# A change to a kernel

A Trainium2 kernel in raw Bass. Each change is traced through the code before it is run; then its result is given, and at the end why.

## The inputs

From the reference program:

~~~python
kernel_name = 'mk_decoder_preln_d1_seqx_r4_7cb0f6'
~~~

The reference program's inputs, by name, type and shape:

~~~text
x: float32 [2, 1024, 256]
ctx_768: float32 [2, 77, 192]
L0_attn_Wq: float32 [256, 256]
L0_attn_bq: float32 [256]
L0_attn_Wk: float32 [256, 256]
L0_attn_bk: float32 [256]
L0_attn_Wv: float32 [256, 256]
L0_attn_bv: float32 [256]
L0_attn_Wo: float32 [256, 256]
L0_attn_bo: float32 [256]
L0_attn_Wrf: float32 [1, 16, 16, 64]
L0_xattn_Wq: float32 [256, 256]
L0_xattn_bq: float32 [256]
L0_xattn_Wk: float32 [192, 256]
L0_xattn_bk: float32 [256]
L0_xattn_Wv: float32 [192, 256]
L0_xattn_bv: float32 [256]
L0_xattn_Wo: float32 [256, 256]
L0_xattn_bo: float32 [256]
L0_ffn_w_q: float32 [256, 512]
L0_ffn_w_k: float32 [256, 512]
L0_ffn_w_gate: float32 [256, 64]
L0_ffn_value_experts: float32 [8, 8, 256, 64]
L0_ffn_output_experts: float32 [8, 8, 64, 256]
~~~

## The kernel

This version passes the check below. Parts that the changes do not touch are left out, as marked.

~~~python
import concourse.bass as bass
from concourse import mybir
from contextlib import ExitStack
def decoder_layer(nc: bass.Bass, d, out: bass.AP):
    fp32 = mybir.dt.float32
    fp32r = mybir.dt.float32r
    bf16 = mybir.dt.bfloat16
    u32 = mybir.dt.uint32
    ALU = mybir.AluOpType
    ACT = mybir.ActivationFunctionType
    AX = mybir.AxisListType
    ACROSS_MAX = bass.bass_isa.ReduceOp.max
    P = 128
    B, S, D = d["x"].shape
    TT = S // P
    CH = 512
    NC = S // CH
    TC = CH // P
    DA = D // P
    HALF = P // 2
    H1, HD1, NF = 16, 16, 64
    V1W = HD1 + 1
    PAIRS1 = H1 // 2
    WIN = 3 * 2 * V1W
    EPS_LN = 1e-5
    H2, HD2 = 8, 32
    DCP, SKV = d["ctxT"].shape[0], d["ctxT"].shape[2] // B
# ... lines 28 to 38 left out
    HK = H3 * HD3
    G = H3 * E3
    BLOCKS = [(c, j) for c in range(NC) for j in range(TC * (c + 1))]
    NB = len(BLOCKS)
    NEP = E3 * PAIRS3
    RING = 8
    LAG = 2
    SLOTS = 2
    AHEAD = 3
    ctx = ExitStack()
    with ctx:
        def sb(name, shape, dt=fp32):
            return ctx.enter_context(nc.sbuf_tensor(name, shape, dt))
        X = sb("X", [P, B, TT, D])
        WkT, WqT, WvT, WoT = (sb(n, [P, DA, D]) for n in ("WkT", "WqT", "WvT", "WoT"))
        W0 = sb("W0", [P, DA, H1 // DA * NF])
        W2q, W2o = sb("W2q", [P, DA, D]), sb("W2o", [P, DA, D])
        Wg = sb("Wg", [P, DA, 96])
        W3q, W3k = sb("W3q", [P, DA, HK]), sb("W3k", [P, DA, HK])
        expert = sb("expert", [P, 4 * D])
        expert_hi, expert_lo = (sb(n, [P, SLOTS, 4 * D], fp32r) for n in ("expert_hi", "expert_lo"))
        wide_hi, wide_lo = (sb(n, [P, DA, S], fp32r) for n in ("wide_hi", "wide_lo"))
        cols = sb("cols", [P, 8])
        rows = sb("rows", [P, 3, D])
        const = sb("const", [P, 2 * P + 96 + G + E3])
        ident = const[:, 0:P]
        eps_blk = const[:, P:2 * P]
# ... lines 66 to 72 left out
        xT = sb("xT", [P, DA, S])
# ... lines 74 to 78 left out
        rstd = sb("rstd", [P, 2, 1])
        top = sb("top", [P, 2, H1])
        rc = sb("rc", [P, 2, H1])
        N1_at = lambda k: min(max(0, k - 1), PAIRS1 - 3) * 2 * V1W
        REGION = 18008
        region = sb("region", [P, REGION])
        at = [0]
        def view(words):
            v = region[:, at[0]:at[0] + words]
            at[0] += words
            assert at[0] <= REGION, at
            return v
# ... lines 91 to 99 left out
        phi_all = view(2 * H1 * NF)
        phi = phi_all.rearrange("p (i n) -> p i n", i=2)
        kk = phi_all.rearrange("p (a s) -> p a s", a=DA)
        phT = view(2 * H1 * NF).rearrange("p (i n) -> p i n", i=2)
        V1_all = view((TT - 1) * H1 * V1W + (PAIRS1 - 1) * 2 * V1W + WIN)
        V1 = V1_all[:, 0:TT * H1 * V1W].rearrange("p (t h w) -> p t h w", t=TT, h=H1)
        mk_all = view(TT * H1)
        mk = mk_all.rearrange("p (t h) -> p t h", t=TT)
# ... lines 108 to 112 left out
        at[0] = 0
        cx = view(2 * D).rearrange("p (i n) -> p i n", i=2)
        cxT = view(2 * DA * P).rearrange("p (i a s) -> p i a s", i=2, a=DA)
        at[0] = 0
        V3 = view(TT * PAIRS3 * 3 * HD3).rearrange("p (t a k) -> p t a k", t=TT, a=PAIRS3)
        V3_heads = V3.rearrange("p t a (i k) -> p t a i k", i=3)[:, :, :, 0:3:2, :]
        V3_ones = V3[:, :, :, HD3:2 * HD3]
        oT = view(PAIRS3 * S).rearrange("p (a s) -> p a s", a=PAIRS3)
        shared = at[0]
        PT = view(RING * CH).rearrange("p (n s) -> p n s", n=RING)
        after = at[0]
# ... lines 124 to 128 left out
        MO = 4
# ... lines 130 to 139 left out
        ps = ctx.enter_context(nc.psum_tensor("ps", [P, 8, CH], fp32))
        PER = dict(
# ... lines 142 to 155 left out
        )
        sem = {n: ctx.enter_context(nc.semaphore(n)) for n in PER}
        single = ("const_in", "cols_in", "rows_in", "kv_in", "x_first", "x_second", "x_next", "w_a", "w_b", "w_c", "v2_placed", "stored",
                  "cleared", "blocks_clear", "casts", "c2k_ps", "c2v_ps", "c2k_sb", "c2v_sb", "dve_step")
        const_in, cols_in, rows_in, kv_in, x_first, x_second, x_next, w_a, w_b, w_c, v2_placed, stored, \
            cleared, blocks_clear, casts, c2k_ps, c2v_ps, c2k_sb, c2v_sb, dve_step = (
                ctx.enter_context(nc.semaphore(n)) for n in single)
        expert_in = ctx.enter_context(nc.semaphore("expert_in"))
        block = ctx.enter_context(nc.Block())
        def until(eng, name, b, k):
            if b * PER[name] + k > 0:
                eng.wait_ge(sem[name], b * PER[name] + k)
        SETUP = 7
        LOADS_KV, LOADS_A, LOADS_B, LOADS_C = 5, 4, 4, 2
        N1_RUNS = [(0, 1, 0), (1, PAIRS1 - 1, 2 * V1W), (PAIRS1 - 1, PAIRS1, 4 * V1W)]
        PIECES = 2 * E3
        V2_RUNS = [(h, max(h * SKV, c * P), min((h + 1) * SKV, (c + 1) * P), c)
                   for c in range(K2C) for h in range(FIRST2[c], FIRST2[c] + HEADS2[c])]
        NEXT_PIECE_AT = {(q - E3 - 1) * PAIRS3 * NC + 2: q for q in range(E3 + SLOTS, PIECES)}
        OFFSET = (0, 10)
        VALUES_AT = OFFSET[1] + TT + 2
        LAST = VALUES_AT + TT
        GATES_AT, GATE_BANK = (VALUES_AT + 1, VALUES_AT + 4), (6, 5)
        SCORES = [(t, c) for t in range(TT) for c in range(t // TC + 1)]
        SCORES_AT = {3: (0, 1, 2), 4: (3, 4), 5: (5, 6), 6: (7, 8), 7: (9, 10), 8: (11,)}
        MAX_ROW_AT, MASKS_AT = 9, 9
        PROJECT_AT = (3, 5, 7, 10)
        SUM_BANK = (3, 7)
        MAX_BANKS = 3
        max_bank = lambda h, m: ((4, 5, 7) if h == 0 else (0, 1, 2))[m % MAX_BANKS]
        PROJECT_FIRST, SCORES_FIRST = 4 * TT, 5 * TT + 4
        ENDS = [sum(TC * (k + 1) for k in range(c + 1)) for c in range(NC)]
        def due(s, lag):
            return [(a, s - OFFSET[a] - lag) for a in range(2) if 0 <= s - OFFSET[a] - lag < TT]
        def piece_used(eng, b, q):
            if q < E3:
                until(eng, "val_ps", b, (q + 1) * TT)
            else:
                until(eng, "mo_used", b, (q - E3 + 1) * PAIRS3 * NC)
        @block.sync
        def _(sp):
            xv = d["x"].rearrange("b (t p) e -> b p t e", p=P)
            ov = out.rearrange("b (t p) e -> b p t e", p=P)
            sp.dma_start(X[:, 0, 0:TC, :], xv[0, :, 0:TC, :]).then_inc(x_first, 16)
            sp.dma_start(const[:, :], d["const"]).then_inc(const_in, 16)
            sp.dma_start(X[:, 0, TC:TT, :], xv[0, :, TC:TT, :]).then_inc(x_second, 16)
            sp.dma_start(rows[:, :, :], d["rows"]).then_inc(rows_in, 16)
            for w, n in ((W2k, "W2k"), (W2v, "W2v"), (ctxT, "ctxT"), (bv2, "bv2"), (neg_f, "neg_f")):
                sp.dma_start(w, d[n]).then_inc(kv_in, 16)
            sp.dma_start(cols[:, :], d["cols"]).then_inc(cols_in, 16)
            for w, n in ((WkT, "WkT"), (WqT, "WqT"), (WvT, "WvT"), (W0, "W0")):
                sp.dma_start(w[:, :, :], d[n]).then_inc(w_a, 16)
            for w, n in ((WoT, "WoT"), (W2q, "W2q"), (W2o, "W2o"), (Wg, "Wg")):
                sp.dma_start(w[:, :, :], d[n]).then_inc(w_b, 16)
            sp.dma_start(W3q[:, :, :], d["W3q"]).then_inc(w_c, 16)
            sp.dma_start(W3k[:, :, :], d["W3k"]).then_inc(w_c, 16)
            sp.dma_start(X[:, 1, :, :], xv[1]).then_inc(x_next, 16)
            sp.wait_ge(blocks_clear, 2)
            sp.wait_ge(c2v_sb, B)
            for bb in range(B):
                for h, r0, r1, c in V2_RUNS:
                    w0 = (h - FIRST2[c]) * V2W
                    sp.dma_start(vblk[r0 - c * P:r1 - c * P, bb, c, w0:w0 + V2W],
                                 v2[r0 - h * SKV:r1 - h * SKV, bb, h, :]).then_inc(v2_placed, 16)
            for b in range(B):
                for q in range(PIECES):
                    g = b * PIECES + q
                    until(sp, "piece_lo", 0, g)
# ... lines 224 to 226 left out
                for i in range(TC):
                    until(sp, "out_ready", b, i + 1)
                    sp.dma_start(ov[b, :, 2 * i:2 * i + 2, :], X[:, b, 2 * i:2 * i + 2, :]).then_inc(stored, 16)
            sp.wait_ge(stored, B * TC * 16)
        @block.gpsimd
        def _(pool):
            cleared_so_far = [0]
            def clear(what, value):
                pool.memset(what, value).then_inc(cleared, 1)
                cleared_so_far[0] += 1
                pool.wait_ge(cleared, cleared_so_far[0])
            clear(minus_half[:, :], -0.5)
            def piece_low(b, q):
                g = b * PIECES + q
                until(pool, "piece_hi", b, q + 1)
                pool.tensor_tensor(expert_lo[:, g % SLOTS, :], expert[:, :],
                                   expert_hi[:, g % SLOTS, :].bitcast(fp32), ALU.subtract
                                   ).then_inc(sem["piece_lo"], 1)
                until(pool, "piece_lo", b, q + 1)
            def queries_low(b, h):
                i, own = h % 2, HALF * (h % 2)
                until(pool, "qq_ready", b, 2 * h + 1)
                if h >= 2:
                    until(pool, "st_ps", b, (h - 1) * NB)
                pool.tensor_tensor(qx[i][own:own + HALF, :], raw[own:own + HALF, 0, :],
                                   qq[i][own:own + HALF, :].bitcast(fp32), ALU.subtract
                                   ).then_inc(sem["qx_ready"], 1)
                until(pool, "qx_ready", b, h + 1)
            for b in range(B):
                def rstd_of(b, a, t):
                    until(pool, "var_ready", b, a * TT + t + 1)
                    pool.tensor_tensor(rstd[:, t % 2, :], ve[:, t % 2, :], minus_half[:, :],
                                       ALU.pow).then_inc(sem["rstd_ready"], 1)
                    until(pool, "rstd_ready", b, a * TT + t + 1)
                def add_bias(b, a, t):
                    until(pool, "xn_ready", b, a * TT + t + 1)
                    if b + a + t == 0:
                        pool.wait_ge(rows_in, 16)
                    pool.tensor_tensor(X[:, b, t, :], X[:, b, t, :], rows[:, 1 + a, :],
                                       ALU.add).then_inc(sem["bias_added"], 1)
                    until(pool, "bias_added", b, a * TT + t + 1)
                def norm_step(b, a, s):
                    if s < TT:
                        rstd_of(b, a, s)
                    if s and a < 2:
                        add_bias(b, a, s - 1)
# ... lines 273 to 282 left out
                until(pool, "oT_ready", b, 0)
                pool.memset(N1w, 0.0).then_inc(sem["windows_clear"], 1)
                until(pool, "windows_clear", b, 1)
                until(pool, "ak_top_ready", b, 1)
                pool.partition_all_reduce(k_max, ak_top, P, ACROSS_MAX).then_inc(sem["k_max_ready"], 1)
                for q in range(SLOTS):
                    piece_low(b, q)
# ... lines 290 to 320 left out
        def _(act):
            def copy(dst, src, name):
                act.activation(dst, src, ACT.Copy).then_inc(sem[name], 1)
            def norm_evac(b, a, t):
                until(act, "xnT_ps", b, a * TT + t + 1)
                if a == 2:
                    act.activation(wide_hi[:, :, t * P:(t + 1) * P],
                                   ps[:, 7, 0:D].rearrange("p (a s) -> p a s", a=DA), ACT.Copy)
                copy(xT[:, :, t * P:(t + 1) * P],
                     ps[:, 7 if a else 3, 0:D].rearrange("p (a s) -> p a s", a=DA), "xT_ready")
            def biased(dst, n, bank, col, ready, name, b):
                c, half = n // 2, n % 2
                until(act, ready, b, n + 1)
                act.activation(dst[:, half, c * CH:(c + 1) * CH], ps[:, bank + n % 2, :], ACT.Identity,
                               bias=cols[:, col + half:col + half + 1]).then_inc(sem[name], 1)
            def piece_high(b, q):
                g = b * PIECES + q
                act.wait_ge(expert_in, 16 * (g + 1))
                if g >= SLOTS:
                    piece_used(act, (g - SLOTS) // PIECES, (g - SLOTS) % PIECES)
                copy(expert_hi[:, g % SLOTS, :], expert[:, :], "piece_hi")
            for t in range(TT):
                norm_evac(0, 0, t)
            act.wait_ge(cols_in, 16)
            act.wait_ge(blocks_clear, 2)
            act.wait_ge(c2k_ps, 1)
            for bb in range(B):
                for a in range(DA):
                    for h in range(4):
                        r = HD2 * h
                        last = act.activation(kblk[r:r + HD2, bb, a, h * SKV:(h + 1) * SKV],
                                              ps[r:r + HD2, a, bb * SKV:(bb + 1) * SKV], ACT.Identity,
                                              bias=cols[r:r + HD2, 6 + a:7 + a])
                last.then_inc(c2k_sb, 1)
            for b in range(B):
                for n in range(2 * NC):
# ... lines 357 to 359 left out
                for t in range(TT):
                    until(act, "fk_sub", b, t + 1)
                    act.activation(E1[:, t, :], E1[:, t, :], ACT.Exp).then_inc(sem["e_ready"], 1)
                    if t % TC == TC - 1:
                        for n in range(2 * (t // TC), 2 * (t // TC) + 2):
                            biased(kqT, n, 4, 0, "q_ps", "q_sb", b)
                def gates(c):
                    until(act, "gate_ps", b, c + 1)
                    act.activation(g3[:, c * TC:(c + 1) * TC].rearrange("p t h e -> p (t h e)"),
                                   ps[:, GATE_BANK[c], 0:TC * G], ACT.Exp, scale=-1.0).then_inc(sem["gate_exp"], 1)
                for s in range(LAST):
# ... lines 371 to 379 left out
                            act.activation(ak_all, ak_all, ACT.Exp).then_inc(sem["w_ready"], 1)
                    for a, t in due(s, 1):
                        until(act, "fT_ps", b, a * TT + t + 1)
                        if t >= 2:
                            until(act, "num_ps", b, a * TT + t - 1)
                        i = t % 2
                        if a == 0:
# ... lines 387 to 407 left out
                def qk_evac(p, n):
                    i, c = n // NC, n % NC
                    until(act, "qk_ps", b, p * 2 * NC + n + 1)
                    if p and n == 0:
                        until(act, "kst_ready", b, 4 * p)
                        until(act, "qx_ready", b, 2 * p)
                        until(act, "kx_ready", b, 2 * p)
                        until(act, "qq_ready", b, 4 * p)
                    act.activation(raw[:, i, c * CH:(c + 1) * CH], ps[:, 6, :], ACT.Copy,
                                   scale=(SCALE3, 1.0)[i]).then_inc(sem["qk_sb"], 1)
                def split(h, k):
                    i, own, oth = h % 2, HALF * (h % 2), HALF * (1 - h % 2)
                    if k == 0:
                        until(act, "qk_sb", b, (h // 2 + 1) * 2 * NC)
                        if h >= 2:
                            until(act, "st_ps", b, (h - 1) * NB)
                        copy(qq[i][own:own + HALF, :], raw[own:own + HALF, 0, :], "qq_ready")
                    elif k == 1:
                        copy(qq[i][oth:oth + HALF, :], raw[own:own + HALF, 0, :], "qq_ready")
                    else:
                        copy(kx[i][own:own + HALF, :], raw[own:own + HALF, 1, :], "kx_ready")
                def masked_high(m):
                    until(act, "mo_ready", b, m + 1)
                    if m >= MO:
                        until(act, "mo_used", b, m - MO + 1)
                    copy(mo_hi[:, m % MO, :], mo[:, m % MO, :], "mo_hi_ready")
                def evacuate(h, c):
                    own, oth, cs = HALF * (h % 2), HALF * (1 - h % 2), slice(c * CH, (c + 1) * CH)
                    until(act, "av_used", b, h * NB + ENDS[c])
                    if h % 2 == 0 and h:
                        until(act, "oT_ready", b, (h // 2 - 1) * NC + c + 1)
                    copy(oT[own:own + HALF, h // 2, cs], ps[own:own + HALF, SUM_BANK[c], :], "o_sb")
                    copy(rden[own:own + HALF, cs], ps[oth:oth + HALF, SUM_BANK[c], :], "o_sb")
# ... lines 441 to 475 left out
        def _(dve):
            steps = [0]
            def step(ins):
                steps[0] += 1
                ins.then_inc(dve_step, 1)
                dve.wait_ge(dve_step, steps[0])
            def norm_stats(b, a, t):
                i = t % 2
                step(dve.bn_stats(st[:, i, :], X[:, b, t, :]))
                step(dve.bn_aggr(mv[:, i, :], st[:, i, :]))
                dve.tensor_scalar(ve[:, i, :], mv[:, i, 1:2], EPS_LN, None, ALU.add).then_inc(sem["var_ready"], 1)
            def norm_apply(b, a, t):
                i, idx = t % 2, a * TT + t
                x = X[:, b, t, :]
                until(dve, "rstd_ready", b, idx + 1)
                if idx >= 2:
                    until(dve, "xnT_ps", b, idx - 1)
                dve.tensor_scalar(xn[:, i, :], x, mv[:, i, 0:1], rstd[:, i, 0:1],
                                  ALU.subtract, ALU.mult).then_inc(sem["xn_ready"], 1)
            dve.memset(kblk[:, :, :, :], 0.0).then_inc(blocks_clear, 1)
            dve.memset(vblk[:, :, :, :], 0.0).then_inc(blocks_clear, 1)
            dve.wait_ge(x_first, 16)
            for t in range(TT):
# ... lines 499 to 504 left out
            dve.wait_ge(const_in, 16)
            dve.wait_ge(kv_in, 16 * LOADS_KV)
            dve.tensor_copy(ident_b[:, :], ident).then_inc(casts, 1)
            dve.tensor_copy(neg[:, :, :], neg_f).then_inc(casts, 1)
            step(dve.memset(v2[:, :, :, HD2:V2W], 1.0))
            for bb in range(B):
                dve.wait_ge(c2v_ps, bb + 1)
                dve.tensor_tensor(v2[:, bb, :, 0:HD2],
                                  ps[0:SKV, 6 + bb, 0:D].rearrange("p (h k) -> p h k", h=H2),
                                  bv2[0:SKV].rearrange("p (h k) -> p h k", h=H2),
                                  ALU.add).then_inc(c2v_sb, 1)
            for b in range(B):
                step(dve.memset(V1_all, 1.0))
                for t in range(TT):
                    until(dve, "v_ps", b, t + 1)
                    dve.tensor_tensor(V1[:, t, :, 0:HD1],
                                      ps[:, 4 + t % 2, 0:D].rearrange("p (h k) -> p h k", h=H1),
                                      rows[:, 0, :].rearrange("p (h k) -> p h k", h=H1),
                                      ALU.add).then_inc(sem["v_sb"], 1)
                for t in range(TT):
                    f = ps[:, 2 - 2 * (t % 2):4 - 2 * (t % 2), :].rearrange("p a (h f) -> p (a h) f", f=NF)
                    until(dve, "fk_ps", b, t + 1)
                    step(dve.tensor_reduce(mk[:, t, :], f, AX.X, ALU.max))
                    if b == 0 and t == 0:
                        dve.wait_ge(v2_placed, 16 * B * len(V2_RUNS))
                    dve.tensor_tensor(E1[:, t, :].rearrange("p (h f) -> p h f", f=NF), f,
                                      mk[:, t, :].unsqueeze(2).broadcast_to([P, H1, NF]),
                                      ALU.subtract).then_inc(sem["fk_sub"], 1)
                until(dve, "kk_ps", b, 1)
                step(dve.scalar_tensor_tensor(ak_all, ps[:, 6, 0:TT * H1], -0.5, mk_all, ALU.mult, ALU.add))
                dve.tensor_reduce(ak_top, ak.rearrange("p t h -> p h t"), AX.X, ALU.max
                                  ).then_inc(sem["ak_top_ready"], 1)
# ... lines 537 to 553 left out
                for s in range(LAST):
                    if s - 2 in GATES_AT:
                        gates(GATES_AT.index(s - 2))
                    if s == 2:
                        until(dve, "za_ps", b, 1)
                        for k0, k1, w0 in N1_RUNS:
                            dens = N1w[:, k0:k1, w0 + HD1:w0 + 2 * V1W:V1W]
                            dve.tensor_tensor(dens, dens, ps[:, 6, 2 * k0:2 * k1].rearrange("p (a i) -> p a i", i=2),
                                              ALU.add).then_inc(sem["n_ready"], 1)
                    for a, t in due(s, 0):
                        i = t % 2
                        H = (H1, H2)[a]
# ... lines 566 to 576 left out
                        if t >= 2:
                            until(dve, "fT_ps", b, a * TT + t - 1)
                        dve.tensor_tensor(o, f, mb, ALU.subtract).then_inc(sem["f_sub"], 1)
                    if s == 0:
                        until(dve, "k_max_ready", b, 1)
                        dve.tensor_tensor(ak, ak, k_max.unsqueeze(1).broadcast_to([P, TT, H1]),
                                          ALU.subtract).then_inc(sem["ak_ready"], 1)
                        until(dve, "w_ready", b, 1)
                        dve.tensor_tensor(V1.rearrange("p t h w -> p (t h) w"), V1.rearrange("p t h w -> p (t h) w"),
# ... lines 586 to 597 left out
                    for a, t in due(s, 2):
                        i = t % 2
                        H, HD, W = (H1, HD1, V1W) if a == 0 else (H2, HD2, V2W)
# ... lines 601 to 610 left out
                    for a, t in due(s, 7):
                        if a:
                            cs = slice(t * P, (t + 1) * P)
                            until(dve, "xT_ready", b, 2 * TT + t + 1)
                            dve.tensor_tensor(wide_lo[:, :, cs], xT[:, :, cs], wide_hi[:, :, cs].bitcast(fp32),
                                              ALU.subtract).then_inc(sem["x_lo"], 1)
                    for a, t in due(s, 4):
                        until(dve, "y_ps", b, a * TT + t + 1)
# ... lines 619 to 622 left out
                dve.tensor_tensor(gT[G:2 * G, :].rearrange("p (i s) -> p i s", i=NC), ps[0:G, 4:4 + NC, :],
                                  gT[0:G, :].bitcast(fp32).rearrange("p (i s) -> p i s", i=NC),
                                  ALU.subtract).then_inc(sem["gT_v"], 1)
                def split(h):
                    i, own, oth = h % 2, HALF * (h % 2), HALF * (1 - h % 2)
                    until(dve, "qk_sb", b, (h // 2 + 1) * 2 * NC)
                    if h >= 2:
                        until(dve, "st_ps", b, (h - 1) * NB)
                    dve.tensor_copy(kst[i][own:own + HALF, :], raw[own:own + HALF, 1, :]
                                    ).then_inc(sem["kst_ready"], 1)
                    until(dve, "kst_ready", b, 2 * h + 1)
                    dve.tensor_tensor(kst[i][oth:oth + HALF, :], raw[own:own + HALF, 1, :],
                                      kst[i][own:own + HALF, :].bitcast(fp32), ALU.subtract
                                      ).then_inc(sem["kst_ready"], 1)
                def maximum(h, m):
                    i, (t, c) = h % 2, SCORES[m]
                    if h >= 2 and m == 0:
                        until(dve, "mxT_ps", b, h - 1)
                    w, at_mx = min(CH, (t + 1) * P - c * CH), t + c * (TT - TC)
                    until(dve, "s_ps", b, h * NB + m + 1)
                    dve.tensor_reduce(mx[:, i, at_mx:at_mx + 1], ps[:, max_bank(h, m), 0:w], AX.X, ALU.max
                                      ).then_inc(sem["s_max"], 1)
                    if m == NB - 1:
                        until(dve, "s_max", b, (h + 1) * NB)
                        dve.tensor_tensor(mx[:, i, TC:TT], mx[:, i, TC:TT], mx[:, i, TT:NB], ALU.max
                                          ).then_inc(sem["tile_max"], 1)
                def max_row(h):
                    i, oth = h % 2, HALF * (1 - h % 2)
                    until(dve, "mxT_ps", b, h + 1)
                    if b == 0 and h < 2:
                        dve.wait_ge(cleared, SETUP)
                    dve.scalar_tensor_tensor(qx[i][oth:oth + TT, :].rearrange("p (t s) -> p t s", t=TT),
                                             ps[0:TT, 6, 0:P].unsqueeze(1).broadcast_to([TT, TT, P]), -1.0,
                                             ident[0:TT, 0:TT].unsqueeze(2).broadcast_to([TT, TT, P]),
                                             ALU.mult, ALU.mult).then_inc(sem["m_row"], 1)
                def normalise(p, c, k=0, parts=1):
                    cs = slice(c * CH + k * CH // parts, c * CH + (k + 1) * CH // parts)
                    until(dve, "o_sb", b, 2 * (NC * (2 * p + 1) + c + 1))
                    step(dve.reciprocal(rden[:, cs], rden[:, cs]))
                    dve.tensor_tensor(oT[:, p, cs], oT[:, p, cs], rden[:, cs], ALU.mult
                                      ).then_inc(sem["oT_ready"], 1)
# ... lines 664 to 686 left out
                def masked(m):
                    p, c = m // NC % PAIRS3, m % NC
                    until(dve, "mask_ps", b, m + 1)
                    if m >= MO:
                        until(dve, "mo_lo_ready", b, m - MO + 1)
                    dve.tensor_tensor(mo[:, m % MO, :], ps[:, m % AHEAD, :], oT[:, p, c * CH:(c + 1) * CH],
                                      ALU.mult).then_inc(sem["mo_ready"], 1)
# ... lines 694 to 699 left out
                for m in range(NC * NEP):
# ... lines 701 to 705 left out
                    dve.tensor_tensor(mo_lo[:, m % MO, :], mo[:, m % MO, :], mo_hi[:, m % MO, :].bitcast(fp32),
                                      ALU.subtract).then_inc(sem["mo_lo_ready"], 1)
                    if 1 <= m <= TC:
                        normalise(PAIRS3 - 1, NC - 1, m - 1, TC)
# ... lines 710 to 717 left out
                for i in range(TC):
                    if i % (TC // NC) == 0:
                        until(dve, "mo_used", b, NC * NEP - NC + 1 + i // (TC // NC))
                    dve.tensor_tensor(X[:, b, 2 * i:2 * i + 2, :],
                                      ps[:, 4 + i, :].rearrange("p (t n) -> p t n", t=2),
                                      X[:, b, 2 * i:2 * i + 2, :], ALU.add).then_inc(sem["out_ready"], 1)
        @block.tensor
        def _(pe):
            mm = pe.matmul
            def norm_transpose(b, a, t):
                idx = a * TT + t
                until(pe, "xn_ready", b, idx + 1)
                until(pe, "xT_ready", b, idx)
                for h in range(DA):
                    last = pe.transpose(ps[:, 7 if a else 3, h * P:(h + 1) * P], xn[:, t % 2, h * P:(h + 1) * P], ident)
                last.then_inc(sem["xnT_ps"], 1)
            def values(b, n):
                e, t = n // TT, n % TT
                g = b * PIECES + e
                if t == 0:
                    until(pe, "piece_lo", b, e + 1)
                if e == 0:
                    until(pe, "x_lo", b, t + 1)
                if 4 <= n < 4 + TT:
                    until(pe, "val_a", b, n - 3)
                elif n >= 4 + TT:
                    until(pe, "val_v", b, n - 3 - TT)
                rows_of, columns = slice(t * P, (t + 1) * P), lambda w, i: w[:, g % SLOTS, i * HK:(i + 1) * HK]
                parts = [(x, w, i) for i in range(DA)
                         for x, w in ((wide_hi, expert_hi), (wide_hi, expert_lo), (wide_lo, expert_hi))]
                for k, (x, w, i) in enumerate(parts):
                    last = mm(ps[:, n % 4, :], x[:, i, rows_of], columns(w, i),
                              start=(k == 0), stop=(k == len(parts) - 1))
                last.then_inc(sem["val_ps"], 1)
            def projection(n, bank, w, name):
                c, half = n // 2, n % 2
                for i in range(DA):
                    last = mm(ps[:, bank + n % 2, :], w[:, i, half * P:(half + 1) * P],
                              xT[:, i, c * CH:(c + 1) * CH], start=(i == 0), stop=(i == DA - 1))
                last.then_inc(sem[name], 1)
            def cross_keys_values():
                pe.wait_ge(kv_in, 16 * LOADS_KV)
                for a in range(DA):
                    for i in range(2):
                        last = mm(ps[:, a, 0:B * SKV], W2k[:, i, a * P:(a + 1) * P], ctxT[:, i, :],
                                  start=(i == 0), stop=(i == 1))
                last.then_inc(c2k_ps, 1)
                for bb in range(B):
                    for i in range(2):
                        last = mm(ps[0:SKV, 6 + bb, 0:D], ctxT[:, i, bb * SKV:(bb + 1) * SKV], W2v[:, i, :],
                                  start=(i == 0), stop=(i == 1))
                    last.then_inc(c2v_ps, 1)
            pe.wait_ge(const_in, 16)
            for t in range(TT):
                norm_transpose(0, 0, t)
            cross_keys_values()
            pe.wait_ge(w_a, 16 * LOADS_A)
            for b in range(B):
                until(pe, "xT_ready", b, TT)
                for n in range(2 * NC):
                    if n >= 2:
                        until(pe, "k_sb", b, n - 1)
                    projection(n, 2, WkT, "k_ps")
                pe.wait_ge(c2v_sb, B)
                if b:
                    until(pe, "out_ready", b - 1, TC)
                for t in range(TT):
                    if t >= 2:
                        until(pe, "v_sb", b, t - 1)
                    for i in range(DA):
                        last = mm(ps[:, 4 + t % 2, 0:D], xT[:, i, t * P:(t + 1) * P], WvT[:, i, :],
                                  start=(i == 0), stop=(i == DA - 1))
                    last.then_inc(sem["v_ps"], 1)
                until(pe, "k_sb", b, 2 * NC)
                pe.wait_ge(c2k_sb, B)
                for t in range(TT):
                    if t == 1:
                        until(pe, "kk_sb", b, 1)
# ... lines 796 to 802 left out
                        last = mm(ps[:, 2 - 2 * (t % 2) + a, :], kqT[:, a, t * P:(t + 1) * P], W0[:, a, :],
                                  start=True, stop=True)
                    last.then_inc(sem["fk_ps"], 1)
                    if t % TC == TC - 1:
                        until(pe, "v_sb", b, TT)
                        for n in range(2 * (t // TC), 2 * (t // TC) + 2):
                            if n >= 2:
                                until(pe, "q_sb", b, n - 1)
# ... lines 811 to 813 left out
                if b == 0:
                    pe.wait_ge(w_b, 16 * LOADS_B)
                def gates(c):
                    until(pe, "xT_ready", b, 2 * TT + (c + 1) * TC)
                    until(pe, "cx_ready", b, 2 * TT)
                    if c:
                        until(pe, "var_ready", b, 3 * TT)
                    for t in range(TC):
                        for i in range(DA):
                            last = mm(ps[:, GATE_BANK[c], t * G:t * G + 96],
                                      xT[:, i, (c * TC + t) * P:(c * TC + t + 1) * P], Wg[:, i, :],
                                      start=(t + i == 0), stop=(t == TC - 1 and i == DA - 1), skip_group_check=True)
                    last.then_inc(sem["gate_ps"], 1)
                for s in range(LAST):
                    for a, t in due(s, 0):
                        if a and t == 0:
                            pe.wait_ge(v2_placed, 16 * B * len(V2_RUNS))
                        if a:
                            until(pe, "q2_sb", b, 2 * (t // TC + 1) if s <= TT + 5 else 2 * NC)
# ... lines 833 to 856 left out
                    if s == 1:
                        until(pe, "e_ready", b, TT)
                        until(pe, "wv_ready", b, 1)
                        for p in range(PAIRS1):
                            for t in range(TT):
                                c0 = (t * PAIRS1 + p) * 2 * V1W
                                last = mm(ps[:, 4 + p // 4, p % 4 * P:p % 4 * P + WIN], E1[:, t, p * P:(p + 1) * P],
                                          V1_all[:, c0:c0 + WIN], start=(t == 0), stop=(t == TT - 1))
                        last.then_inc(sem["n_ps"], 1)
                    for a, t in due(s, 2):
                        until(pe, "fT_sb", b, a * TT + t + 1)
# ... lines 868 to 909 left out
                            until(pe, "fT_sb", b, 2 * TT)
                        values(b, t)
                def project(p, n):
                    w, c = (W3q, W3k)[n // NC], n % NC
                    until(pe, "qk_sb", b, p * 2 * NC + n)
                    if n in (0, 2 * NC - 1) and p:
                        until(pe, "m_row", b, 2 * p - 1 + (n > 0))
                    for i in range(DA):
                        last = mm(ps[:, 6, :], w[:, i, p * P:(p + 1) * P], xT[:, i, c * CH:(c + 1) * CH],
                                  start=(i == 0), stop=(i == DA - 1))
                    last.then_inc(sem["qk_ps"], 1)
                def scores(h, m):
                    i, (t, c) = h % 2, SCORES[m]
                    if h == 0 and m == 0:
                        until(pe, "gT_v", b, 1)
                    if h == 1 and m == 0:
                        until(pe, "val_v", b, TT * (E3 - 1))
                    if m == 0:
                        until(pe, "qq_ready", b, 2 * h + 2)
                        until(pe, "kst_ready", b, 2 * h + 2)
                    until(pe, "s_max", b, h * NB + m + 1 - MAX_BANKS)
                    w, diagonal = min(CH, (t + 1) * P - c * CH), c == t // TC
                    last = mm(ps[:, max_bank(h, m), 0:w], qq[i][:, t * P:(t + 1) * P], kst[i][:, c * CH:c * CH + w],
                              start=True, stop=not diagonal)
                    if diagonal:
                        last = mm(ps[:, max_bank(h, m), w - P:w], ident_b[:, :], neg[:, 0, :], start=False, stop=True)
                    last.then_inc(sem["s_ps"], 1)
                def max_rows(h):
                    until(pe, "tile_max", b, h + 1)
                    until(pe, "qk_sb", b, min((h + 1) // 2 + 1, PAIRS3) * 2 * NC - (h % 2 and h + 1 < H3))
                    pe.transpose(ps[0:TT, 6, 0:P], mx[:, h % 2, 0:TT], ident).then_inc(sem["mxT_ps"], 1)
# ... lines 941 to 951 left out
                       PT[:, g % RING, lo:CH], start=(j == 0), stop=(j == TC * (c + 1) - 1)
                       ).then_inc(sem["av_used"], 1)
                if b == 0:
                    pe.wait_ge(w_c, 16 * LOADS_C)
                    pe.wait_ge(casts, 2)
                    pe.wait_ge(cleared, SETUP)
                for n in range(TT, TT * E3):
                    if n == TT + 1:
# ... lines 960 to 971 left out
                def mask(m):
                    n, c = m // NC, m % NC
                    e, p = n // PAIRS3, n % PAIRS3
                    until(pe, "mo_ready", b, m - AHEAD + 1)
                    until(pe, "picks_ready", b, e + 1)
                    mm(ps[:, m % AHEAD, :], picks(e)[:, p * P:(p + 1) * P], gT[:, c * CH:(c + 1) * CH],
                       start=True, stop=True).then_inc(sem["mask_ps"], 1)
# ... lines 979 to 1031 left out
def kernel(x, ctx_768, L0_attn_Wq, L0_attn_bq, L0_attn_Wk, L0_attn_bk, L0_attn_Wv, L0_attn_bv, L0_attn_Wo,
# ... lines 1033 to 1038 left out
    P = 128
    arr = lambda a: np.asarray(a)
    def halves(w):
        w = arr(w)
        return w.reshape(w.shape[0] // P, P, -1).transpose(1, 0, 2)
    x, c = arr(x), arr(ctx_768)
    B, S, D = x.shape
    DC = c.shape[2]
    f = x.dtype
    wrf = arr(L0_attn_Wrf)[0]
    H1, HD1, NF = wrf.shape
# ... lines 1050 to 1053 left out
    E, H, _, K = ve.shape
# ... lines 1055 to 1059 left out
    TT = S // P
    const = np.concatenate([
        np.eye(P), np.where(r // NF == k // NF, 1e-6, 0.0),
        (r // HD1 == np.arange(96)[None, :]), (r % (H * E) == np.arange(H * E)[None, :]),
        np.tile(np.arange(E)[None, :], (P, 1))], axis=1).astype(f)
    data = {
# ... lines 1066 to 1070 left out
        "W2q": halves(L0_xattn_Wq), "W2o": halves(L0_xattn_Wo),
        "W2k": arr(L0_xattn_Wk).reshape(2, DC // 2, D).transpose(1, 0, 2),
        "W2v": arr(L0_xattn_Wv).reshape(2, DC // 2, D).transpose(1, 0, 2),
        "Wg": np.concatenate([halves(L0_ffn_w_gate), np.zeros((P, 2, 96 - E * H), f)], axis=2), "W3q": halves(L0_ffn_w_q), "W3k": halves(L0_ffn_w_k),
        "value_experts": ve, "output_experts": oe,
        "cols": np.concatenate([two(L0_attn_bq), two(L0_attn_bk), two(L0_xattn_bq), two(L0_xattn_bk)], axis=1),
        "rows": np.broadcast_to(np.stack([arr(L0_attn_bv), arr(L0_attn_bo), arr(L0_xattn_bo)])[None], (P, 3, D)),
        "bv2": np.broadcast_to(arr(L0_xattn_bv)[None], (P, D)),
# ... lines 1079 to 1084 left out
    for name, a in data.items():
        a = np.ascontiguousarray(a)
        arrays[f"in_{name}"] = a
        d[name] = nc.dram_tensor(f"in_{name}", a.shape, mybir.dt.from_np(a.dtype), kind="ExternalInput").ap()
    out = nc.dram_tensor("out_0", (B, S, D), mybir.dt.from_np(x.dtype), kind="ExternalOutput").ap()
# ... lines 1090 to 1093 left out
~~~

## The check

Each version is built for the chip and then run in the instruction-level simulator with its race detector on. The run must end, and the outputs must be finite and agree with the reference within bounds. A version can fail by a data race, a semaphore race, a deadlock, NaN or inf, wrong values, a read of memory that it has not written, or a refusal by the build. The simulator fills memory that was never written with NaN and refuses most reads of bytes that still belong to an earlier tile.

## Change 1, to the kernel above

~~~diff
--- before.py
+++ after.py
@@ -41,7 +41,7 @@
     BLOCKS = [(c, j) for c in range(NC) for j in range(TC * (c + 1))]
     NB = len(BLOCKS)
     NEP = E3 * PAIRS3
-    RING = 8
+    RING = 4
     LAG = 2
     SLOTS = 2
     AHEAD = 3
@@ -54,9 +54,9 @@
         W0 = sb("W0", [P, DA, H1 // DA * NF])
         W2q, W2o = sb("W2q", [P, DA, D]), sb("W2o", [P, DA, D])
         Wg = sb("Wg", [P, DA, 96])
-        W3q, W3k = sb("W3q", [P, DA, HK]), sb("W3k", [P, DA, HK])
         expert = sb("expert", [P, 4 * D])
         expert_hi, expert_lo = (sb(n, [P, SLOTS, 4 * D], fp32r) for n in ("expert_hi", "expert_lo"))
+        W3_hi, W3_lo = (sb(n, [P, 2, DA, HK], fp32r) for n in ("W3_hi", "W3_lo"))
         wide_hi, wide_lo = (sb(n, [P, DA, S], fp32r) for n in ("wide_hi", "wide_lo"))
         cols = sb("cols", [P, 8])
         rows = sb("rows", [P, 3, D])
@@ -80,7 +80,7 @@
         top = sb("top", [P, 2, H1])
         rc = sb("rc", [P, 2, H1])
         N1_at = lambda k: min(max(0, k - 1), PAIRS1 - 3) * 2 * V1W
-        REGION = 18008
+        REGION = 15960
         region = sb("region", [P, REGION])
         at = [0]
         def view(words):
@@ -100,7 +100,6 @@
         phi_all = view(2 * H1 * NF)
         phi = phi_all.rearrange("p (i n) -> p i n", i=2)
         kk = phi_all.rearrange("p (a s) -> p a s", a=DA)
-        phT = view(2 * H1 * NF).rearrange("p (i n) -> p i n", i=2)
         V1_all = view((TT - 1) * H1 * V1W + (PAIRS1 - 1) * 2 * V1W + WIN)
         V1 = V1_all[:, 0:TT * H1 * V1W].rearrange("p (t h w) -> p t h w", t=TT, h=H1)
         mk_all = view(TT * H1)
@@ -113,6 +112,7 @@
         at[0] = 0
         cx = view(2 * D).rearrange("p (i n) -> p i n", i=2)
         cxT = view(2 * DA * P).rearrange("p (i a s) -> p i a s", i=2, a=DA)
+        phT = view(2 * H1 * NF).rearrange("p (i n) -> p i n", i=2)
         at[0] = 0
         V3 = view(TT * PAIRS3 * 3 * HD3).rearrange("p (t a k) -> p t a k", t=TT, a=PAIRS3)
         V3_heads = V3.rearrange("p t a (i k) -> p t a i k", i=3)[:, :, :, 0:3:2, :]
@@ -156,9 +156,9 @@
         )
         sem = {n: ctx.enter_context(nc.semaphore(n)) for n in PER}
         single = ("const_in", "cols_in", "rows_in", "kv_in", "x_first", "x_second", "x_next", "w_a", "w_b", "w_c", "v2_placed", "stored",
-                  "cleared", "blocks_clear", "casts", "c2k_ps", "c2v_ps", "c2k_sb", "c2v_sb", "dve_step")
+                  "cleared", "w3_hi", "w3_lo", "blocks_clear", "casts", "c2k_ps", "c2v_ps", "c2k_sb", "c2v_sb", "dve_step")
         const_in, cols_in, rows_in, kv_in, x_first, x_second, x_next, w_a, w_b, w_c, v2_placed, stored, \
-            cleared, blocks_clear, casts, c2k_ps, c2v_ps, c2k_sb, c2v_sb, dve_step = (
+            cleared, w3_hi, w3_lo, blocks_clear, casts, c2k_ps, c2v_ps, c2k_sb, c2v_sb, dve_step = (
                 ctx.enter_context(nc.semaphore(n)) for n in single)
         expert_in = ctx.enter_context(nc.semaphore("expert_in"))
         block = ctx.enter_context(nc.Block())
@@ -166,7 +166,7 @@
             if b * PER[name] + k > 0:
                 eng.wait_ge(sem[name], b * PER[name] + k)
         SETUP = 7
-        LOADS_KV, LOADS_A, LOADS_B, LOADS_C = 5, 4, 4, 2
+        LOADS_KV, LOADS_A, LOADS_B = 5, 4, 4
         N1_RUNS = [(0, 1, 0), (1, PAIRS1 - 1, 2 * V1W), (PAIRS1 - 1, PAIRS1, 4 * V1W)]
         PIECES = 2 * E3
         V2_RUNS = [(h, max(h * SKV, c * P), min((h + 1) * SKV, (c + 1) * P), c)
@@ -207,8 +207,6 @@
                 sp.dma_start(w[:, :, :], d[n]).then_inc(w_a, 16)
             for w, n in ((WoT, "WoT"), (W2q, "W2q"), (W2o, "W2o"), (Wg, "Wg")):
                 sp.dma_start(w[:, :, :], d[n]).then_inc(w_b, 16)
-            sp.dma_start(W3q[:, :, :], d["W3q"]).then_inc(w_c, 16)
-            sp.dma_start(W3k[:, :, :], d["W3k"]).then_inc(w_c, 16)
             sp.dma_start(X[:, 1, :, :], xv[1]).then_inc(x_next, 16)
             sp.wait_ge(blocks_clear, 2)
             sp.wait_ge(c2v_sb, B)
@@ -217,6 +215,10 @@
                     w0 = (h - FIRST2[c]) * V2W
                     sp.dma_start(vblk[r0 - c * P:r1 - c * P, bb, c, w0:w0 + V2W],
                                  v2[r0 - h * SKV:r1 - h * SKV, bb, h, :]).then_inc(v2_placed, 16)
+            sp.dma_start(expert[:, :], d["W3q"]).then_inc(w_c, 16)
+            sp.wait_ge(w3_lo, 1)
+            sp.dma_start(expert[:, :], d["W3k"]).then_inc(w_c, 16)
+            sp.wait_ge(w3_lo, 2)
             for b in range(B):
                 for q in range(PIECES):
                     g = b * PIECES + q
@@ -283,6 +285,13 @@
                 until(pool, "oT_ready", b, 0)
                 pool.memset(N1w, 0.0).then_inc(sem["windows_clear"], 1)
                 until(pool, "windows_clear", b, 1)
+                if b == 0:
+                    for i in range(2):
+                        pool.wait_ge(w3_hi, i + 1)
+                        pool.tensor_tensor(W3_lo[:, i].rearrange("p a n -> p (a n)"), expert[:, :],
+                                           W3_hi[:, i].rearrange("p a n -> p (a n)").bitcast(fp32), ALU.subtract
+                                           ).then_inc(w3_lo, 1)
+                        pool.wait_ge(w3_lo, i + 1)
                 until(pool, "ak_top_ready", b, 1)
                 pool.partition_all_reduce(k_max, ak_top, P, ACROSS_MAX).then_inc(sem["k_max_ready"], 1)
                 for q in range(SLOTS):
@@ -360,6 +369,11 @@
                 for t in range(TT):
                     until(act, "fk_sub", b, t + 1)
                     act.activation(E1[:, t, :], E1[:, t, :], ACT.Exp).then_inc(sem["e_ready"], 1)
+                    if b == 0 and t in (1, 4):
+                        i = t // 4
+                        act.wait_ge(w_c, 16 * (i + 1))
+                        act.activation(W3_hi[:, i].rearrange("p a n -> p (a n)"), expert[:, :], ACT.Copy
+                                       ).then_inc(w3_hi, 1)
                     if t % TC == TC - 1:
                         for n in range(2 * (t // TC), 2 * (t // TC) + 2):
                             biased(kqT, n, 4, 0, "q_ps", "q_sb", b)
@@ -380,6 +394,8 @@
                             act.activation(ak_all, ak_all, ACT.Exp).then_inc(sem["w_ready"], 1)
                     for a, t in due(s, 1):
                         until(act, "fT_ps", b, a * TT + t + 1)
+                        if a + t == 0:
+                            until(act, "n_ps", b, 1)
                         if t >= 2:
                             until(act, "num_ps", b, a * TT + t - 1)
                         i = t % 2
@@ -516,12 +532,6 @@
             for b in range(B):
                 step(dve.memset(V1_all, 1.0))
                 for t in range(TT):
-                    until(dve, "v_ps", b, t + 1)
-                    dve.tensor_tensor(V1[:, t, :, 0:HD1],
-                                      ps[:, 4 + t % 2, 0:D].rearrange("p (h k) -> p h k", h=H1),
-                                      rows[:, 0, :].rearrange("p (h k) -> p h k", h=H1),
-                                      ALU.add).then_inc(sem["v_sb"], 1)
-                for t in range(TT):
                     f = ps[:, 2 - 2 * (t % 2):4 - 2 * (t % 2), :].rearrange("p a (h f) -> p (a h) f", f=NF)
                     until(dve, "fk_ps", b, t + 1)
                     step(dve.tensor_reduce(mk[:, t, :], f, AX.X, ALU.max))
@@ -530,6 +540,11 @@
                     dve.tensor_tensor(E1[:, t, :].rearrange("p (h f) -> p h f", f=NF), f,
                                       mk[:, t, :].unsqueeze(2).broadcast_to([P, H1, NF]),
                                       ALU.subtract).then_inc(sem["fk_sub"], 1)
+                    until(dve, "v_ps", b, t + 1)
+                    dve.tensor_tensor(V1[:, t, :, 0:HD1],
+                                      ps[:, 4 + t % 2, 0:D].rearrange("p (h k) -> p h k", h=H1),
+                                      rows[:, 0, :].rearrange("p (h k) -> p h k", h=H1),
+                                      ALU.add).then_inc(sem["v_sb"], 1)
                 until(dve, "kk_ps", b, 1)
                 step(dve.scalar_tensor_tensor(ak_all, ps[:, 6, 0:TT * H1], -0.5, mk_all, ALU.mult, ALU.add))
                 dve.tensor_reduce(ak_top, ak.rearrange("p t h -> p h t"), AX.X, ALU.max
@@ -778,18 +793,11 @@
                     if n >= 2:
                         until(pe, "k_sb", b, n - 1)
                     projection(n, 2, WkT, "k_ps")
+                until(pe, "k_sb", b, 2 * NC)
+                pe.wait_ge(c2k_sb, B)
                 pe.wait_ge(c2v_sb, B)
                 if b:
                     until(pe, "out_ready", b - 1, TC)
-                for t in range(TT):
-                    if t >= 2:
-                        until(pe, "v_sb", b, t - 1)
-                    for i in range(DA):
-                        last = mm(ps[:, 4 + t % 2, 0:D], xT[:, i, t * P:(t + 1) * P], WvT[:, i, :],
-                                  start=(i == 0), stop=(i == DA - 1))
-                    last.then_inc(sem["v_ps"], 1)
-                until(pe, "k_sb", b, 2 * NC)
-                pe.wait_ge(c2k_sb, B)
                 for t in range(TT):
                     if t == 1:
                         until(pe, "kk_sb", b, 1)
@@ -803,8 +811,16 @@
                         last = mm(ps[:, 2 - 2 * (t % 2) + a, :], kqT[:, a, t * P:(t + 1) * P], W0[:, a, :],
                                   start=True, stop=True)
                     last.then_inc(sem["fk_ps"], 1)
+                    if t >= 2:
+                        until(pe, "v_sb", b, t - 1)
+                    if t >= TC:
+                        until(pe, "q_sb", b, 2 * (t // TC))
+                    for i in range(DA):
+                        last = mm(ps[:, 4 + t % 2, 0:D], xT[:, i, t * P:(t + 1) * P], WvT[:, i, :],
+                                  start=(i == 0), stop=(i == DA - 1))
+                    last.then_inc(sem["v_ps"], 1)
                     if t % TC == TC - 1:
-                        until(pe, "v_sb", b, TT)
+                        until(pe, "v_sb", b, t + 1)
                         for n in range(2 * (t // TC), 2 * (t // TC) + 2):
                             if n >= 2:
                                 until(pe, "q_sb", b, n - 1)
@@ -910,13 +926,15 @@
                             until(pe, "fT_sb", b, 2 * TT)
                         values(b, t)
                 def project(p, n):
-                    w, c = (W3q, W3k)[n // NC], n % NC
+                    which, c = n // NC, n % NC
                     until(pe, "qk_sb", b, p * 2 * NC + n)
                     if n in (0, 2 * NC - 1) and p:
                         until(pe, "m_row", b, 2 * p - 1 + (n > 0))
-                    for i in range(DA):
-                        last = mm(ps[:, 6, :], w[:, i, p * P:(p + 1) * P], xT[:, i, c * CH:(c + 1) * CH],
-                                  start=(i == 0), stop=(i == DA - 1))
+                    parts = [(w, x, i) for i in range(DA)
+                             for w, x in ((W3_hi, wide_hi), (W3_lo, wide_hi), (W3_hi, wide_lo))]
+                    for k, (w, x, i) in enumerate(parts):
+                        last = mm(ps[:, 6, :], w[:, which, i, p * P:(p + 1) * P], x[:, i, c * CH:(c + 1) * CH],
+                                  start=(k == 0), stop=(k == len(parts) - 1))
                     last.then_inc(sem["qk_ps"], 1)
                 def scores(h, m):
                     i, (t, c) = h % 2, SCORES[m]
@@ -952,7 +970,7 @@
                        PT[:, g % RING, lo:CH], start=(j == 0), stop=(j == TC * (c + 1) - 1)
                        ).then_inc(sem["av_used"], 1)
                 if b == 0:
-                    pe.wait_ge(w_c, 16 * LOADS_C)
+                    pe.wait_ge(w3_lo, 2)
                     pe.wait_ge(casts, 2)
                     pe.wait_ge(cleared, SETUP)
                 for n in range(TT, TT * E3):
@@ -1071,7 +1089,7 @@
         "W2q": halves(L0_xattn_Wq), "W2o": halves(L0_xattn_Wo),
         "W2k": arr(L0_xattn_Wk).reshape(2, DC // 2, D).transpose(1, 0, 2),
         "W2v": arr(L0_xattn_Wv).reshape(2, DC // 2, D).transpose(1, 0, 2),
-        "Wg": np.concatenate([halves(L0_ffn_w_gate), np.zeros((P, 2, 96 - E * H), f)], axis=2), "W3q": halves(L0_ffn_w_q), "W3k": halves(L0_ffn_w_k),
+        "Wg": np.concatenate([halves(L0_ffn_w_gate), np.zeros((P, 2, 96 - E * H), f)], axis=2), "W3q": halves(L0_ffn_w_q).reshape(P, -1), "W3k": halves(L0_ffn_w_k).reshape(P, -1),
         "value_experts": ve, "output_experts": oe,
         "cols": np.concatenate([two(L0_attn_bq), two(L0_attn_bk), two(L0_xattn_bq), two(L0_xattn_bk)], axis=1),
         "rows": np.broadcast_to(np.stack([arr(L0_attn_bv), arr(L0_attn_bo), arr(L0_xattn_bo)])[None], (P, 3, D)),
~~~

### Trace

1. Hunks in order.
- `RING` goes 8 to 4, so `PT` loses 4*CH = 2048 words.
- `W3q, W3k` leave; `W3_hi, W3_lo` [P, 2, DA, HK] fp32r arrive.
- `REGION` drops 2048 words. `phT` moves behind `cxT`, at region words 1024..3072.
- Semaphores `w3_hi`, `w3_lo` are added; `LOADS_C` goes.
- SP stages W3q and W3k through `expert`. Pool subtracts into `W3_lo`; ACT copies into `W3_hi` at t = 1 and 4.
- ACT gains `until(act, "n_ps", b, 1)`.
- DVE and PE interleave the V projection (banks 4, 5) with the feature loop; the `k_sb` and `c2k_sb` waits move up.
- `project` uses six split products; PE waits `w3_lo` 2. The host reshapes the two weights to [P, -1].

2. Shapes and space. CH is 512, and two 512-column banks cover S with NC = 2, TC = 4, TT = 8. DA = 2 gives D = 256, and `columns` slices `i * HK` of 4*D = 1024 words, so HK = 512. `expert[:, :]` takes 1024 words and one weight has DA*HK = 1024. Removed weights: 2*1024*4 = 8192 B. Added: 2*2048*4 = 16384 B. Region saves 8192 B. The net is zero.

3. Do the region layouts still fit 15960 words? The first loses `phT` (2048), and the one with `PT` loses 2048. V3 is 8*4*3*64 = 6144 and oT 4096, so `shared` = 10240 and `after` = 12288, formerly 14336. The short `cx` layout is 512+512+2048 = 3072. The views after `after` and any at `shared` are left out, so their fit cannot be formed; every view chained after `after` does shift down by the same 2048.

4. Staging through `expert`. SP issues W3q after the `v2` copies (which wait `c2v_sb` B), with `w_c` 16. ACT at b = 0, t = 1 waits 16, copies, `w3_hi` 1. Pool waits that, reads `expert` and `W3_hi`, gives `w3_lo` 1. SP waits 1 and only then overwrites `expert`: both readers are done. At t = 4, i = 4//4 = 1 and ACT waits 32. Pool then reaches `w3_lo` 2, which SP awaits before the first expert piece. The two `w_c` DMAs are never in flight together, so no partial count can satisfy a wait.

5. Can this staging deadlock? ACT at t = 1 needs SP, which needs `c2v_sb`, raised by DVE before its batch loop. DVE at t = 0 needs `v2_placed`, whose DMAs precede W3q. Pool reaches the subtraction after `windows_clear`; its printed waits before that need no feature step. Pool's `ak_top_ready` wait comes after, so DVE finishing all eight tiles is not a prerequisite. No cycle shows in the printed lines.

6. Operand legality. ACT Copy from fp32 into fp32r, and a Pool subtract of SBUF operands into fp32r, match the forms used for `expert_hi` and `expert_lo`. Pool touches no PSUM. In `project`, `w[:, which, i, p * P:(p + 1) * P]` is 128 columns and the moving operand 512 columns, one bank; partitions come from dim 0 alone. Start and stop fall on k = 0 and k = 5.

7. Are `wide_hi` and `wide_lo` complete before `project`? `values(b, t)` for e = 0 waits `x_lo` t+1 for t up to 7, and `wide_lo` is made after `xT_ready`, which follows the `wide_hi` write on ACT. The project call sites are partly left out, but `PROJECT_FIRST` is 32, past those first eight values. For reuse in batch 1, ACT rewrites `wide_hi` only after a later `xnT_ps`; the Trainium skill's TensorE page says matmuls complete in program order, so the old projections have read it.

8. V interleave, banks 4 and 5. At t = 0, 1 the V matmul writes bank 4, then 5; `out_ready` of the previous batch still precedes both. At t = 2, `v_sb` 1 frees bank 4. At t = 3, after V, PE waits `v_sb` 4, so q projections n = 0, 1 may use 4 and 5. At t = 4, `q_sb` 2 frees both before V returns. At t = 7, `v_sb` 8 precedes n = 2 and 3. Each bank handover has its line.

9. Does that interleave lock? DVE at t does `fk_sub` first and then `v_ps` t+1; PE issues fk of t and V of t in that order. ACT at t = 3 waits `q_ps`, which needs `v_sb` 4, which needs no q result. PE at t = 4 needs `q_sb` 2, raised by ACT at t = 3, before its `w_c` 32 wait at t = 4. The chain advances.

10. Moved waits. `k_sb` 2*NC and `c2k_sb` B now precede the loop, so bank 2, 3 fk matmuls and bank 0, 1 fk matmuls still follow the k evacuations and cross-key evacuations. `c2v_sb` protects banks 6 and 7. Deleting the old V loop loses no wait. V reads `xT` later than before, but ACT rewrites `xT` only after a later PE transpose.

11. `phT` alias. The first-layout lines before `phi_all` are left out. Words 0..1024 already belonged to `cx` and `cxT`, used during the s loop, so what lies there must be finished early. E1, 8192 words, fits that, and the added wait points there too. E1 is last read by the `n_ps` matmuls at s = 1; ACT waits `n_ps` before the first evacuation at s = 1. PE needs `wv_ready` for those matmuls, which DVE gives at s = 0 after ACT's `w_ready`. No loop arises.

12. V3 also covers 1024..3072. With OFFSET 10, the last `phT` read by lag-2 products comes at s = 19, and the first value at s = VALUES_AT = 20. The V3 evacuation follows `val_ps`, after those reads on PE. The V3 ones write is left out; as one view it also covers `cxT`, read later than `phT`.

13. RING = 4. With LAG = 2, exp of block g needs slot g-4, whose product is issued before block g's turn, so progress holds. Is PT's overlay still safe? Something sits at `shared` in left-out lines; had `mo` (4*512) been there, mask work from `MASKS_AT = 9` would meet the last blocks 92..95, now in slots 0..3 instead of 4..7. The location of `mo` is not shown, so no failure follows.

14. Weighing. No fault is established. The riskiest new access is ACT writing `phT` over early-layout bytes, closed by `until(act, "n_ps", b, 1)`; the residual doubt is the halved ring against the unseen views at `shared`. The forecast is a pass.

Verdict before the run: it passes the check (chance of passing: 66 in 100).

### Result

The version passed the check.

## Why change 1 passed

A near version deadlocked:

~~~text
DeadlockException: Deadlock detected!
simulate(): machine quiescent with 65 timeline(s) still parked — deadlock:
  core 0 I-249: parked on SemWait { wait: SyncWait { sync_type: semaphore, id: 188, ant_name: Some("w3_hi"), wait_mode: sem_ge_imm, wait_value: Some(1), wait_reg: None }, receive_overhead_ns: 35 }
  core 0 I-2631: parked on SemWait { wait: SyncWait { sync_type: semaphore, id: 185, ant_name: Some("v2_placed"), wait_mode: sem_ge_imm, wait_value: Some(384), wait_reg: None }, receive_overhead_ns: 7 }
[cut]
~~~

From that version to this one:

~~~diff
--- before.py
+++ after.py
@@ -208,8 +208,4 @@
             for w, n in ((WoT, "WoT"), (W2q, "W2q"), (W2o, "W2o"), (Wg, "Wg")):
                 sp.dma_start(w[:, :, :], d[n]).then_inc(w_b, 16)
-            for i, n in enumerate(("W3q", "W3k")):
-                if i:
-                    sp.wait_ge(w3_lo, i)
-                sp.dma_start(expert[:, :], d[n]).then_inc(w_c, 16)
             sp.dma_start(X[:, 1, :, :], xv[1]).then_inc(x_next, 16)
             sp.wait_ge(blocks_clear, 2)
@@ -220,4 +216,7 @@
                     sp.dma_start(vblk[r0 - c * P:r1 - c * P, bb, c, w0:w0 + V2W],
                                  v2[r0 - h * SKV:r1 - h * SKV, bb, h, :]).then_inc(v2_placed, 16)
+            sp.dma_start(expert[:, :], d["W3q"]).then_inc(w_c, 16)
+            sp.wait_ge(w3_lo, 1)
+            sp.dma_start(expert[:, :], d["W3k"]).then_inc(w_c, 16)
             sp.wait_ge(w3_lo, 2)
             for b in range(B):
~~~

The change most easily breaks in SP's program order, because staging through `expert` puts a wait into SP's stream. DVE at `t == 0` of batch 0 waits `dve.wait_ge(v2_placed, 16 * B * len(V2_RUNS))` before its first `fk_sub`. ACT copies W3q into `W3_hi` only at `t in (1, 4)`, after `until(act, "fk_sub", b, t + 1)`, so after `fk_sub` 2. Pool needs that copy's `w3_hi` before it raises `w3_lo`.

The passing version issues every `v2_placed` DMA before `sp.wait_ge(w3_lo, 1)`, so DVE is released first and the chain runs on.

The near version put `sp.wait_ge(w3_lo, i)` with i = 1 ahead of those DMAs. SP then waits on Pool, Pool on ACT, ACT on DVE, and DVE on DMAs that SP has not issued. The message fits: I-249 is parked on `w3_hi` 1, likely Pool's first subtraction, and I-2631 on `v2_placed` 384, likely DVE's wait. The cut lines hide the SP and ACT entries.

The deciding rule comes from the code: a blocked wait on SP holds back every DMA written after it, and no engine may depend on one of those to release the wait.

On a chip. No chip run of this version is shown, and a pass in the simulator leaves that open.

The trace in hindsight. The forecast was right. Step 5 decided it: "DVE at t = 0 needs `v2_placed`, whose DMAs precede W3q" is exactly the order that the near version reverses. Recounted: removed weights 8192 B, added 16384 B, region saving 8192 B; `after` 12288; last lag-2 step 10 + 7 + 2 = 19, before `VALUES_AT` 20. Steps 3, 11, 12 and 13 rested partly on left-out lines: the views at `shared` and `after`, the place of E1, the `wv_ready` increment, the V3 ones write and the ring's waits. The pass settles the doubts about the region layouts and the halved ring for the simulator only.

To carry over. When a staging buffer adds a wait to a DMA-issuing queue, list the DMAs written after the wait and check that no engine in the chain that must release it first waits for one of them.
